# A change to a kernel

A Trainium2 kernel in raw Bass. Each change is traced through the code before it is run; then its result is given, and at the end why.

## The inputs

The reference program's inputs, by name, type and shape:

~~~text
x: float32 [2, 256, 256]
ctx_1024: float32 [2, 4096, 256]
mask_1x1xSxS2_bk1: bool [1, 1, 256, 4096]
L0_xattn_w_q: float32 [256, 256]
L0_xattn_b_q: float32 [256]
L0_xattn_w_k: float32 [256, 256]
L0_xattn_b_k: float32 [256]
L0_xattn_w_v: float32 [256, 256]
L0_xattn_b_v: float32 [256]
L0_xattn_w_o: float32 [256, 256]
L0_xattn_b_o: float32 [256]
L0_attn_Wq: float32 [256, 256]
L0_attn_Wk: float32 [256, 256]
L0_attn_Wv: float32 [512, 256]
L0_attn_Wg: float32 [512, 256]
L0_attn_Wo: float32 [256, 512]
L0_attn_gnorm_w: float32 [128]
L0_ffn_gate_w: float32 [256, 8]
L0_ffn_gate_b: float32 [8]
L0_ffn_expert_w: float32 [8, 256, 256]
L0_ffn_expert_b: float32 [8, 256]
~~~

## The kernel

This version passes the check below. Parts that the changes do not touch are left out, as marked.

~~~python
from contextlib import ExitStack, contextmanager
import numpy as np
import concourse.bass as bass
from concourse import mybir
F32 = mybir.dt.float32
BF16 = mybir.dt.bfloat16
I32 = mybir.dt.int32
U8 = mybir.dt.uint8
U16 = mybir.dt.uint16
ALU = mybir.AluOpType
ACT = mybir.ActivationFunctionType
AXX = mybir.AxisListType.X
AXXY = mybir.AxisListType.XY
P = 128
NB = 2
NQ = 256
D = 256
NKEY = 4096
NBLK = NKEY // P
NH, DK = 16, 16
QT = NQ // P
TT = NB * QT
KIN = D // P
KB = 7
CH = KB * P
HC = CH // 2
G = 4
NG = NH // G
STAGES = NB * NG
E1 = DK + 1
PADV = 32
VROW = NH * E1 + PADV - E1
NCH = 5
W0_OWN = NBLK - KB * (NCH - 1)
K_PART = (0, 1, 2, 0, 1, 0)
Q_PART = (0, 0, 0, 1, 1, 2)
NPROD = len(K_PART)
MROW = NPROD * DK
KROWS = MROW + 3
HF = P // DK
# ... lines 41 to 45 left out
NE = 8
# ... lines 47 to 49 left out
TILES = QT * G
NT = STAGES * TILES
# ... lines 52 to 58 stand in the diff
    for m in range(NT):
        st, i = divmod(m, TILES)
# ... lines 61 to 63 left out
TILE_STEP = tile_steps()
TILES_AT = {n: [m for m in range(NT) if TILE_STEP[m] == n] for n in range(-1, NU)}
# ... lines 66 to 75 stand in the diff
    XB_USES += [("rows", ROWS_AT[n_])] if n_ in ROWS_AT and ROWS_AT[n_] > 1 else []
# ... lines 77 to 90 stand in the diff
         ("y", 2), ("y", 3), ("w", 1), ("n3", 2), ("n3", 3), ("w", 2), ("w", 3)]
SIDES = [("ro", 0), ("ro", 1), ("logit", 0), ("logit", 1), ("bias", 0), ("ro", 2), ("ro", 3), ("bias", 1),
         ("logit", 2), ("logit", 3), ("bias", 2), ("bias", 3)]
TURN_AT = {what: n for n, what in enumerate(TURNS)}
SIDE_AT = {what: n for n, what in enumerate(SIDES)}
TB, SIDE = 0, 2
AT_BANKS = (0, 1, 5, 6)
# ... lines 98 to 101 left out
PAIR_BANKS = (5, 6, 1, 7)
RET_BANKS = (1, 7, 3, 4)
class Chunk:
    def __init__(self, sems, it, loop):
        self.sems, self.it, self.loop = sems, it, loop
    def __getitem__(self, name):
        return self.sems[name]
    def at(self, name, n):
        return self.sems[name], (self.it * PER[name] + n if self.loop else n)
def build(nc, a):
    with ExitStack() as ctx:
# ... lines 113 to 116 left out
        ident = sb("ident", [P, P])
        identb = sb("identb", [P, P], BF16)
        ones = sb("ones", [P, P])
        onesb = sb("onesb", [3, 512], BF16)
        x_in = sb("x_in", [P, TT, D])
        xbo = sb("xbo", [P, TT, D])
        xn = sb("xn", [P, TT, D])
        xnT = sb("xnT", [P, KIN, TT * P])
        wq = sb("wq", [P, KIN, D])
        wk = sb("wk", [P, KIN, D])
        wv = sb("wv", [P, KIN, D])
        wo = sb("wo", [P, KIN, D])
        bq = sb("bq", [P, KIN])
        bq4 = sb("bq4", [P, KIN])
        bk = sb("bk", [P, KIN])
        bv = sb("bv", [P, KIN])
        bo_row = sb("bo_row", [P, D])
# ... lines 134 to 140 left out
        index = sb("index", [1, NCH])
        code = sb("code", [1, 2, NCH])
        blocks = sb("blocks", [P, NBLK])
        flags = sb("flags", [P, 2, NBLK])
        wnd = sb("wnd", [1, 12, NCH])
        first_of = sb("first_of", [1, NCH])
        chunk_list = sb("chunk_list", [1, NCH], I32)
        n_more = sb("n_more", [1, 1], I32)
        only_first = sb("only_first", [1, 1], I32)
        pad_row = sb("pad_row", [1, NCH])
# ... lines 151 to 157 left out
        ctxT = sb("ctxT", [P, NB, KIN, CH])
# ... lines 159 to 162 left out
        kpart = sb("kpart", [P, KIN, 3, CH], BF16)
        kstack = sb("kstack", [P, NB, NH, CH], BF16)
        qstack = sb("qstack", [P, NH, NB, NQ], BF16)
        vals = sb("vals", [P, NB, KB, VROW])
# ... lines 167 to 178 left out
        stats = sb("stats", [P, TT, 6])
# ... lines 180 to 195 left out
        qpart = prob_room[:, 0:KIN * 3 * TT * P // 2].bitcast(BF16).rearrange("p (f c t) -> p f c t", f=KIN, c=3)
        q_rest = prob_room[:, KIN * 3 * TT * P // 2:KIN * 3 * TT * P // 2 + KIN * TT * P].rearrange("p (f t) -> p f t", f=KIN)
        ctx_loop = w_late[:, 0:NB * KIN * CH].rearrange("p (b f k) -> p b f k", b=NB, f=KIN)
# ... lines 199 to 215 left out
        at_tok = late2[:, 0:TT * D].rearrange("p (t c) -> p t c", t=TT)
        y_tok = late2[:, 1024:1024 + TT * NV].rearrange("p (t c) -> p t c", t=TT)
# ... lines 218 to 224 stand in the diff
            dve_post out_written settled windows_added""".split()
        s = {n: sem(n) for n in names}
        mask_loaded = [sem(f"mask_loaded{t}") for t in range(QT)]
        last = Chunk({n: sem(n) for n in PER}, 0, False)
        loop_sems = {n: sem(f"loop_{n}") for n in PER}
        block = ctx.enter_context(nc.Block())
        def settle(eng):
# ... lines 232 to 242 stand in the diff
        def _(sp):
# ... lines 244 to 256 stand in the diff
                sp.dma_start(mask_k[:, :, :], a["maskT"][bass.ds(first * P, CH), :].rearrange("(t p) q -> p t q", p=P)
# ... lines 258 to 312 stand in the diff
            loops_done(sp, more)
            settle(sp)
            load_masks(last, first)
            window(last, True)
            for t in range(TT):
                sp.wait_ge(s["pair_read"], NE * (t + 1))
                sp.dma_start(a["out"][t * P:(t + 1) * P, :], x_in[:, t, :]).then_inc(s["out_written"], 16)
            sp.wait_ge(s["out_written"], 16 * TT)
        @block.gpsimd
        def _(pool):
            constants = ((onesb[:, :], 1.0), (ones[:, :], 1.0), (acc[:, :, :, :], 0.0), (mrun[:, :, :], FLOOR_NEG), (vals[:, :, :, :], 1.0))
# ... lines 324 to 330 stand in the diff
                pool.tensor_copy(pad[:, :], which).then_inc(c["pad_taken"], 1)
                pool.wait_ge(*c.at("pad_taken", 1))
# ... lines 333 to 335 left out
                pool.wait_ge(*c.at("k_cut", 2))
                settle(pool)
                for kt in range(1, KB):
                    keys = slice(kt * P, (kt + 1) * P)
# ... lines 340 to 346 left out
            def window(c, late):
                for st in range(STAGES):
                    pool.wait_ge(*c.at("alpha_ready", st + 1))
                    settle(pool)
                    pool.tensor_tensor(acc[:, st, :, :], acc[:, st, :, :],
# ... lines 352 to 358 stand in the diff
                hide_rest(c, pads[:, bass.ds(c.it + 1, 1)])
                window(c, False)
                settle(pool)
            hide_rest(last, pads[:, 0:1])
# ... lines 363 to 388 stand in the diff
                if n >= 2:
                    if c.loop:
                        settle(pe)
                    pe.wait_ge(*release(c, *PAIRS[n - 2]))
# ... lines 393 to 442 stand in the diff
                    pe.wait_ge(*c.at("hide_first", 2))
                    if masked:
                        pe.wait_ge(*c.at("hide_rest", 1))
                pair = take_pair(c, "m", m)
                h = G * g + j
                for half_ in range(2):
                    out = bank[:, pair + half_, 0:HC]
                    hides = masked or half_ == 0
                    mm = pe.matmul(out, qstack[0:MROW, h, b, qt * P:(qt + 1) * P], kstack[0:MROW, b, h, half_ * HC:(half_ + 1) * HC],
                                   start=True, stop=not hides, skip_group_check=True)
                    if masked:
                        mm = pe.matmul(out, identb[:, :], hide_q[:, qt, half_ * HC:(half_ + 1) * HC], start=False, stop=True, skip_group_check=True)
                    elif half_ == 0:
                        pe.matmul(out[:, 0:P], identb[:, :], hide_q[:, qt, 0:P], start=False, stop=True, skip_group_check=True)
                mm.then_inc(c["max_ready"], 1)
            def take_last_bank(c, kind, st):
                n = XB_AT[kind, st]
                if n:
                    if c.loop:
                        settle(pe)
                    kind, st = XB_USES[n - 1]
                    pe.wait_ge(*c.at("mrows_ready" if kind == "rows" else "combined", st + 1))
            def turn_rows(c, st):
                pe.wait_ge(*c.at("max_cut", st + 1))
                take_last_bank(c, "rows", st)
                for qt in range(QT):
                    mm = pe.transpose(xbank_b[0:3 * G, qt * P:(qt + 1) * P],
                                      mpart[:, st % 2, qt, :, :].rearrange("p c h -> p (c h)"), identb[:, :])
                mm.then_inc(c["rows_turned"], 1)
            def turn_outputs(c, st):
                pe.wait_ge(*c.at("outT_ready", st + 1))
                take_last_bank(c, "out", st)
                for qt in range(QT):
                    mm = pe.transpose(bank[:, XB, qt * P:(qt + 1) * P], outT[:, st % 2, qt * P:(qt + 1) * P], ident[:, :])
                mm.then_inc(c["out_turned"], 1)
            def scores(c, u, jj, masked):
                st, kt = divmod(u, KB)
                b, g = divmod(st, NG)
                n = 2 * u + jj
# ... lines 482 to 488 stand in the diff
                    h = G * g + 2 * jj + hh
                    mm = pe.matmul(out[:, hh * NQ:(hh + 1) * NQ], kstack[0:KROWS, b, h, kt * P:(kt + 1) * P], qstack[0:KROWS, h, b, :],
                                   start=(hh == 0 or not hides), stop=not hides, skip_group_check=True)
                if hides:
                    mm = pe.matmul(out, identb[:, :], hide_k[:, kt, :].unsqueeze(1).to_broadcast([P, 2, NQ]),
                                   start=False, stop=True, skip_group_check=True)
                mm.then_inc(c["score_ready"], 1)
            def weighted(c, u):
# ... lines 497 to 501 left out
                for j in range(G):
                    e = (G * g + j) * E1
                    mm = pe.matmul(bank[32 * j:32 * j + PADV, OB, 0:NQ], vals[:, b, kt, e:e + PADV],
                                   prob[:, (2 * u + j // 2) % PROBS, (j % 2) * NQ:(j % 2 + 1) * NQ], start=(kt == 0), stop=(kt == KB - 1),
# ... lines 506 to 529 stand in the diff
                    st, kt = divmod(n, KB)
# ... lines 531 to 536 left out
                    if tiles:
                        max_tile(c, tiles.pop(0), masked)
# ... lines 539 to 545 stand in the diff
                    if n in ROWS_AT:
                        turn_rows(c, ROWS_AT[n])
                    if tail and n == AT_TURNED:
                        pe.wait_ge(*c.at("max_read", NT))
# ... lines 550 to 736 left out
            for pr in range(1, 4):
# ... lines 738 to 765 stand in the diff
                act.wait_ge(*c.at("k_ready", n + 1))
                if n >= 2:
                    if c.loop:
                        settle(act)
                    act.wait_ge(*c.at(f"k_stacked{n - 2}", 96))
# ... lines 771 to 794 stand in the diff
                    if c.loop:
                        settle(act)
                    act.wait_ge(*c.at(f"mrows_loaded{st % 2}", 16 * (st // 2)))
                act.copy(mrows[:, st % 2, :], xbank_b[0:3 * G, 0:NQ]).then_inc(c["mrows_ready"], 1)
                act.wait_ge(*c.at("diff_ready", st + 1))
# ... lines 800 to 804 left out
            def outputs_out(c, st):
                act.wait_ge(*c.at("prob_used", KB * (st + 1)))
# ... lines 807 to 810 left out
                act.copy(outT[:, st % 2, :], bank[:, OB, 0:NQ]).then_inc(c["outT_ready"], 1)
            def exps(c, n):
                u, jj = divmod(n, 2)
                act.wait_ge(*c.at("score_ready", n + 1))
                if jj == 0 and u >= 3:
                    if c.loop:
# ... lines 817 to 823 stand in the diff
                assert TURNS[len(takes)] == (kind, t)
                act.wait_ge(s["turned"], len(takes) + 1)
                act.activation(out, src, ACT.Identity if "bias" in how else ACT.Copy, **how).then_inc(s["turn_taken"], 1)
# ... lines 827 to 829 left out
            def take_at(t):
                act.wait_ge(s["turned"], TURN_AT["at", t] + 1)
                act.activation(xnT[:, 0, t * P:(t + 1) * P], bank[:, turn_bank("at", t), 0:P], ACT.Identity, bias=bv[:, 0:1]).then_inc(s["at_half"], 1)
# ... lines 833 to 847 stand in the diff
                    if n and n % KB == 0:
# ... lines 849 to 854 stand in the diff
                        take_at(1)
# ... lines 856 to 860 left out
            def take_v(t):
                act.wait_ge(s["proj_ready"], 3 * t + 2)
                act.copy(v_tok[:, t, :], bank[:, 3, :]).then_inc(s["v_taken"], 1)
# ... lines 864 to 921 left out
        def _(dve):
# ... lines 923 to 928 left out
            def pre(ins, wait=True):
                then("dve_pre", ins, wait)
# ... lines 931 to 942 left out
            def normalize(which, src, tiles, done, between=()):
                t0, m = tiles[0], len(tiles)
                for t in tiles:
                    then(which, dve.bn_aggr(moments[:, t, :], stats[:, t, :]), t == tiles[-1])
                then(which, dve.tensor_scalar(nw[:, 0, 0:m], moments[:, t0:t0 + m, 1], EPS, None, ALU.add))
                rsqrt(which, nw[:, 0, 0:m], nw[:, 1, 0:m], nw[:, 2, 0:m], nw[:, 3, 0:m], between)
                for t in tiles:
                    dve.tensor_scalar(xn[:, t, :], src[:, t, :], moments[:, t, 0:1], nw[:, 3, t - t0:t - t0 + 1],
                                      ALU.subtract, ALU.mult).then_inc(s[done], 1)
            def layernorms(which, src, tiles, done, between=()):
                for t in tiles:
                    then(which, dve.bn_stats(stats[:, t, :], src[:, t, :]), t == tiles[-1])
                normalize(which, src, tiles, done, between)
# ... lines 956 to 961 stand in the diff
            starts = code[:, 1, :]
# ... lines 963 to 968 left out
            pre(dve.tensor_tensor(sums3.rearrange("p (c k) -> p c k", c=NBLK), quads[:, :, 0, :], quads[:, :, 1, :], ALU.add))
# ... lines 970 to 978 stand in the diff
                return row[:, 0:W0_OWN], row[:, W0_OWN:].rearrange("p (w k) -> p w k", k=KB)
            low, rest = windows_of(0)
            pre(dve.tensor_reduce(wnd[:, 0, 0:1], low, AXX, ALU.max), False)
            pre(dve.tensor_reduce(wnd[:, 0, 1:NCH], rest, AXX, ALU.max))
# ... lines 983 to 1006 stand in the diff
                def link(ins, wait=True):
                    done[0] += 1
                    ins.then_inc(c["dve_chain"], 1)
                    if wait:
                        dve.wait_ge(*c.at("dve_chain", done[0]))
                def keys_cut(n):
                    f = n % KIN
                    pair = A0 + 2 * (PAIR_AT["k", n] % 2)
                    rest = k_rest[:, n % 2, :]
                    dve.wait_ge(*c.at("k_hi", n + 1))
# ... lines 1017 to 1032 stand in the diff
                    dve.wait_ge(*c.at("max_ready", m + 1))
                    dve.tensor_reduce(cneg[:, st % 2, i:i + 1], bank[:, pair:pair + 2, 0:HC], AXXY, ALU.max, negate=True).then_inc(c["max_read"], 1)
                    if i == TILES - 1:
                        dve.wait_ge(*c.at("max_read", m + 1))
                        new_maximum(st)
                def new_maximum(st):
# ... lines 1039 to 1045 left out
                    dve.tensor_tensor(mdiff[:, st % 2, :], mnew[:, :], mrun[:, st, :], ALU.subtract).then_inc(c["diff_ready"], 1)
# ... lines 1047 to 1051 left out
                    link(dve.tensor_tensor(mrest[:, :, :], mv, mp[:, :, 0, :], ALU.subtract), wait=False)
                    link(dve.tensor_tensor(mp[:, :, 1, :], mv, mp[:, :, 0, :], ALU.subtract))
                    dve.tensor_tensor(mp[:, :, 2, :], mrest[:, :, :], mp[:, :, 1, :], ALU.subtract).then_inc(c["max_cut"], 1)
                    dve.wait_ge(*c.at("diff_ready", st + 1))
                    link(dve.tensor_copy(mrun[:, st, :], mnew[:, :]))
                def combine(st):
                    dve.wait_ge(*c.at("scaled", st + 1))
                    if c.loop:
                        settle(dve)
                    dve.wait_ge(*c.at("out_turned", st + 1))
# ... lines 1062 to 1081 stand in the diff
                    if n in OUT_AT:
                        combine(OUT_AT[n])
# ... lines 1084 to 1269 left out
~~~

## The check

Each version is built for the chip and then run in the instruction-level simulator with its race detector on. The run must end, and the outputs must be finite and agree with the reference within bounds. A version can fail by a data race, a semaphore race, a deadlock, NaN or inf, wrong values, a read of memory that it has not written, or a refusal by the build. The simulator fills memory that was never written with NaN and refuses most reads of bytes that still belong to an earlier tile.

## Change 1, to the kernel above

~~~diff
--- before.py
+++ after.py
@@ -52,7 +52,7 @@
 NU = STAGES * KB
 NVP = 4
 PROBS = 6
-WARM_UP = 24
+WARM_UP, WARM_AGAIN, WARM_LAST = 12, 6, 12
 FIRST_TILES = 12
 def tile_steps():
     out = []
@@ -66,10 +66,12 @@
 LAST_TILE = [TILE_STEP[st * TILES + TILES - 1] for st in range(STAGES)]
 ROWS_AT = {LAST_TILE[st] + 3: st for st in range(1, STAGES)}
 OUT_AT = {KB * (st + 1) + 1: st for st in range(STAGES - 1)}
-FIRST = [("k", 0), ("q", 0), ("k", 1)] + [("m", m) for m in range(8)] + [("k", 2), ("m", 8), ("m", 9), ("k", 3)]
-PAIRS = FIRST + [("m", m) for m in range(10, NT)]
+LATER = {4: ("k", 3), 14: ("v", 0), 18: ("v", 1)}
+PAIRS = [("k", 0), ("k", 1)] + [("m", m) for m in range(8)] + [("k", 2)] + [("m", m) for m in range(8, FIRST_TILES)]
+for n_ in range(NU):
+    PAIRS += [("m", m) for m in TILES_AT[n_]] + ([LATER[n_]] if n_ in LATER else [])
 PAIR_AT = {what: n for n, what in enumerate(PAIRS)}
-A0, S0, OB, XB = 0, 4, 6, 7
+A0, QB, S0, OB, XB = 0, 2, 4, 6, 7
 XB_USES = [("rows", 0), ("rows", 1)]
 for n_ in range(NU):
     XB_USES += [("out", OUT_AT[n_])] if n_ in OUT_AT else []
@@ -77,14 +79,14 @@
 XB_USES += [("out", STAGES - 1)]
 XB_AT = {what: n for n, what in enumerate(XB_USES)}
 AT_TURNED = 46
-DVE_CHAIN = 6 + 5 * STAGES
-PER = {"k_ready": 4, "k_hi": 4, "k_taken": 4, "k_cut": 4, "xnT_ready": 1, "xnT_evac": 2, "q_ready": KIN, "q_hi": KIN,
-       "q_taken": KIN, "q_cut": KIN, "v_ready": 8, "v_evac": 8, "max_ready": NT, "max_read": NT, "diff_ready": STAGES,
+DVE_CHAIN = 5 * STAGES
+PER = {"k_ready": 4, "k_hi": 4, "k_taken": 4, "k_mid": 4, "k_cut": 4, "v_ready": NVP + 2, "v_evac": NVP + 2,
+       "max_ready": NT, "max_read": NT, "diff_ready": STAGES,
        "max_cut": STAGES, "alpha_ready": STAGES, "rows_turned": STAGES, "mrows_ready": STAGES, "score_ready": 2 * NU,
        "prob_ready": 2 * NU, "prob_used": NU, "outT_ready": STAGES, "out_turned": STAGES, "scaled": STAGES,
        "combined": STAGES, "hide_first": 2, "hide_rest": 1, "pad_taken": 1, "masks_loaded": 32, "ctx_loaded0": 16, "ctx_loaded1": 16,
        "mrows_loaded0": 8 * STAGES, "mrows_loaded1": 8 * STAGES,
-       "k_stacked0": 96, "k_stacked1": 96, "k_stacked2": 96, "k_stacked3": 96, "q_stacked0": 96, "q_stacked1": 96,
+       "k_stacked0": 96, "k_stacked1": 96, "k_stacked2": 96, "k_stacked3": 96,
        "dve_chain": DVE_CHAIN}
 TURNS = [("at", 0), ("at", 1), ("n2", 0), ("n2", 1), ("at", 2), ("at", 3), ("qk", 0), ("n2", 2), ("qk", 1),
          ("n2", 3), ("qk", 2), ("qk", 3), ("y", 0), ("y", 1), ("n3", 0), ("n3", 1), ("w", 0),
@@ -218,7 +220,7 @@
         bank = ctx.enter_context(nc.psum_tensor("bank", [P, 8, 512], F32))
         xbank_b = bank[:, XB, :].bitcast(BF16)
         names = """x_loaded index_loaded wk_loaded wq_loaded wv_loaded w_loaded wo_loaded late_loaded const_ready ident_ready ones_loaded
-            wq_ready dve_pre xn_ready seen_ready seen_summed list_ready clear_ready pad_ready pad_spread pad_copied
+            bias_loaded wq_ready xnT_ready xnT_evac q_ready q_hi q_taken q_mid q_cut q_stacked0 q_stacked1 rest_ready dve_pre xn_ready seen_ready seen_summed list_ready clear_ready pad_ready pad_spread pad_copied
             xbo_ready at_ready at_half o_ready x1_taken n2_ready n3_ready turned turn_taken
             proj_ready v_taken tanh_ready rope_read rope_ready gated_ready att_ready att_done ret_ready
             sq_ready y_ready side_ready side_taken neg_max exp_ready w_ready pair_ready pair_read
@@ -232,11 +234,10 @@
             eng.sem_inc(s["settled"], 1)
         @contextmanager
         def each_window(eng, count):
-            with eng.Fori(0, 2) as twos:
-                with eng.If(twos * 2 < count):
-                    with eng.Fori(0, 2) as ones_:
-                        with eng.If(twos * 2 + ones_ < count):
-                            yield Chunk(loop_sems, twos * 2 + ones_, True)
+            with eng.If(count > 0):
+                with eng.Fori(0, NCH - 1) as it:
+                    with eng.If(it < count):
+                        yield Chunk(loop_sems, it, True)
         def loops_done(eng, count):
             eng.wait_ge(s["windows_added"], count + 1)
         @block.sync
@@ -244,13 +245,16 @@
             for t in range(QT):
                 sp.dma_start(mask_all[:, t, :], a["mask"][t * P:(t + 1) * P, :]).then_inc(mask_loaded[t], 16)
             sp.dma_start(index[:, :], a["index"]).then_inc(s["index_loaded"], 16)
+            sp.dma_start(bq[:, :], a["bq"]).then_inc(s["bias_loaded"], 16)
+            sp.dma_start(bk[:, :], a["bk"]).then_inc(s["bias_loaded"], 16)
+            sp.dma_start(wk[:, :, :], a["wk"].rearrange("(c p) n -> p c n", p=P)).then_inc(s["wk_loaded"], 16)
             sp.wait_ge(s["const_ready"], 1)
             sp.dma_start(kstack[MROW:KROWS, :, :, :].rearrange("r b h k -> r (b h k)").rearrange("r (n k) -> r n k", k=512),
                          onesb[:, :].unsqueeze(1).to_broadcast([3, NB * NH * CH // 512, 512])).then_inc(s["ones_loaded"], 16)
-            def load_ctx(c, first, tile):
-                for b in range(NB):
-                    sp.dma_start(tile[:, b, :, :], a["ctxT"][b, :, bass.ds(first * P, CH)].rearrange("(f p) k -> p f k", p=P)
-                                 ).then_inc(c[f"ctx_loaded{b}"], 16)
+            sp.dma_start(wv[:, :, :], a["wv"].rearrange("(c p) n -> p c n", p=P)).then_inc(s["wv_loaded"], 16)
+            def load_ctx(c, b, first, tile):
+                sp.dma_start(tile[:, b, :, :], a["ctxT"][b, :, bass.ds(first * P, CH)].rearrange("(f p) k -> p f k", p=P)
+                             ).then_inc(c[f"ctx_loaded{b}"], 16)
             def load_masks(c, first):
                 sp.dma_start(mask_q[:, :, :], a["mask"][:, bass.ds(first * P, CH)].rearrange("(t p) k -> p t k", p=P)
                              ).then_inc(c["masks_loaded"], 16)
@@ -258,55 +262,67 @@
                              ).then_inc(c["masks_loaded"], 16)
             def stack_keys(c, n):
                 b, f = divmod(n, KIN)
-                sp.wait_ge(*c.at("k_cut", n + 1))
-                for i, part in enumerate(K_PART):
-                    sp.dma_start(kstack[DK * i:DK * (i + 1), b, f * HF:(f + 1) * HF, :], kpart[:, f, part, :]).then_inc(c[f"k_stacked{n}"], 16)
-            def stack_queries(c, f):
-                sp.wait_ge(*c.at("q_cut", f + 1))
-                for i, part in enumerate(Q_PART):
-                    sp.dma_start(qstack[DK * i:DK * (i + 1), f * HF:(f + 1) * HF, :, :].rearrange("r h b q -> r h (b q)"),
-                                 qpart[:, f, part, :]).then_inc(c[f"q_stacked{f}"], 16)
+                for part, ready in enumerate(("k_hi", "k_mid", "k_cut")):
+                    sp.wait_ge(*c.at(ready, n + 1))
+                    for i in range(NPROD):
+                        if K_PART[i] == part:
+                            sp.dma_start(kstack[i:MROW:NPROD, b, f * HF:(f + 1) * HF, :], kpart[:, f, part, :]).then_inc(c[f"k_stacked{n}"], 16)
+            def stack_queries(f):
+                for part, ready in enumerate(("q_hi", "q_mid", "q_cut")):
+                    sp.wait_ge(s[ready], f + 1)
+                    for i in range(NPROD):
+                        if Q_PART[i] == part:
+                            sp.dma_start(qstack[i:MROW:NPROD, f * HF:(f + 1) * HF, :, :].rearrange("r h b q -> r h (b q)"),
+                                         qpart[:, f, part, :]).then_inc(s[f"q_stacked{f}"], 16)
             def load_rows(c, st):
                 b, g = divmod(st, NG)
                 sp.wait_ge(*c.at("mrows_ready", st + 1))
                 sp.dma_start(qstack[MROW:KROWS, G * g:G * g + G, b, :], mrows[:, st % 2, :]).then_inc(c[f"mrows_loaded{st % 2}"], 16)
             def window(c, late):
                 stack_keys(c, 0)
-                stack_queries(c, 0)
                 stack_keys(c, 1)
-                stack_queries(c, 1)
                 if late:
                     sp.dma_start(w_ret[:, :, :], a["w_ret"].rearrange("(c p) n -> p c n", p=P)).then_inc(s["late_loaded"], 16)
                     sp.dma_start(w_reto[:, :, :], a["w_reto"].rearrange("(c p) n -> p c n", p=P)).then_inc(s["late_loaded"], 16)
                 load_rows(c, 0)
                 stack_keys(c, 2)
+                load_rows(c, 1)
                 stack_keys(c, 3)
-                load_rows(c, 1)
+                load_rows(c, 2)
                 if late:
+                    sp.dma_start(wo[:, :, :], a["wo"].rearrange("(c p) n -> p c n", p=P)).then_inc(s["wo_loaded"], 16)
+                    sp.dma_start(bv[:, :], a["bv"]).then_inc(s["wo_loaded"], 16)
                     sp.dma_start(w_gate[:, :, :], a["w_gate"].rearrange("(c p) n -> p c n", p=P)).then_inc(s["late_loaded"], 16)
                     sp.dma_start(b_exp[:, :], a["b_exp"]).then_inc(s["late_loaded"], 16)
                     sp.dma_start(rope[:, :, :, :], a["rope"]).then_inc(s["late_loaded"], 16)
                     sp.dma_start(decay[:, :, :], a["decay"]).then_inc(s["late_loaded"], 16)
                     sp.dma_start(gn[:, :], a["gn"].rearrange("(p a) -> p a", a=1)).then_inc(s["late_loaded"], 16)
                     sp.dma_start(gb_row[:, :], a["gb"].rearrange("(a n) -> a n", a=1).to_broadcast([P, NE])).then_inc(s["late_loaded"], 16)
+                load_rows(c, 3)
+                load_rows(c, 4)
+                if late:
                     sp.wait_ge(*c.at("k_taken", 4))
-                    sp.wait_ge(*c.at("v_evac", 8))
+                    sp.wait_ge(*c.at("v_evac", NVP + 2))
                     sp.dma_start(w_exp[0], a["w_exp"][:, 0:P, :].rearrange("e p n -> p e n")).then_inc(s["late_loaded"], 16)
                     sp.wait_ge(*c.at("k_stacked2", 96))
                     sp.wait_ge(*c.at("k_stacked3", 96))
                     sp.dma_start(w_exp[1], a["w_exp"][:, P:2 * P, :].rearrange("e p n -> p e n")).then_inc(s["late_loaded"], 16)
-                for st in range(2, STAGES):
+                for st in range(5, STAGES):
                     load_rows(c, st)
             sp.wait_ge(s["list_ready"], 1)
             first = sp.value_load(chunk_list[0:1, 0:1], min_val=0, max_val=NBLK - KB)
-            load_ctx(last, first, ctxT)
-            sp.wait_ge(s["list_ready"], 3)
+            load_ctx(last, 0, first, ctxT)
+            stack_queries(0)
+            load_ctx(last, 1, first, ctxT)
+            stack_queries(1)
+            sp.wait_ge(s["rest_ready"], 1)
             more = sp.value_load(n_more[0:1, 0:1], min_val=0, max_val=NCH - 1)
             with each_window(sp, more) as c:
                 loops_done(sp, c.it)
                 settle(sp)
                 nxt = sp.value_load(chunk_list[0:1, bass.ds(c.it + 1, 1)], min_val=0, max_val=NBLK - KB)
-                load_ctx(c, nxt, ctx_loop)
+                for b in range(NB):
+                    load_ctx(c, b, nxt, ctx_loop)
                 load_masks(c, nxt)
                 window(c, False)
                 settle(sp)
@@ -324,7 +340,7 @@
             for where, value in constants:
                 pool.memset(where, value).then_inc(s["const_ready"], 1)
             pool.wait_ge(s["const_ready"], 5)
-            pool.wait_ge(s["list_ready"], 3)
+            pool.wait_ge(s["list_ready"], 2)
             more = pool.value_load(n_more[0:1, 0:1], min_val=0, max_val=NCH - 1)
             pool.wait_ge(s["pad_copied"], 1)
             def hide_rest(c, which):
@@ -352,7 +368,7 @@
                                        alpha[:, st % 4, :].unsqueeze(2).to_broadcast([P, TILES, E1]), ALU.mult).then_inc(c["scaled"], 1)
                     if late and st == 2:
                         pool.wait_ge(s["w_loaded"], 16)
-                        pool.wait_ge(s["x_loaded"], 16 * TT)
+                        pool.wait_ge(s["x_loaded"], 16)
                         for t in range(TT):
                             pool.tensor_tensor(xbo[:, t, :], x_in[:, t, :], bo_row[:, :], ALU.add).then_inc(s["xbo_ready"], 1)
             with each_window(pool, more) as c:
@@ -363,26 +379,40 @@
             window(last, True)
         @block.tensor
         def _(pe):
+            def warm_up(count):
+                for _ in range(count):
+                    pe.matmul(bank[:, A0 + 1, 0:P], ones[:, :], ones[:, :], start=True, stop=True)
             pe.wait_ge(s["const_ready"], 2)
-            pe.wait_ge(s["ident_ready"], 16 + 1)
-            for _ in range(WARM_UP):
-                pe.matmul(bank[:, OB, 0:P], ident[:, :], ident[:, :], start=True, stop=True)
+            warm_up(WARM_UP)
+            pe.wait_ge(s["ident_ready"], 16)
+            for t in range(TT):
+                pe.wait_ge(s["xn_ready"], t + 1)
+                for f in range(KIN):
+                    mm = pe.transpose(bank[:, S0 + f, t * P:(t + 1) * P], xn[:, t, f * P:(f + 1) * P], ident[:, :])
+            mm.then_inc(s["xnT_ready"], 1)
+            warm_up(WARM_AGAIN)
+            pe.wait_ge(s["wq_ready"], 2)
+            pe.wait_ge(s["xnT_evac"], KIN)
+            def queries(f):
+                for i in range(KIN):
+                    mm = pe.matmul(bank[:, QB + f, :], wq[:, i, f * P:(f + 1) * P], xnT[:, i, :], start=(i == 0), stop=(i == KIN - 1))
+                mm.then_inc(s["q_ready"], 1)
+            queries(0)
             pe.wait_ge(s["seen_ready"], 2)
             pe.matmul(bank[0:1, XB, 0:2 * NBLK], ones[:, 0:1], flags[:, :, :].rearrange("p a b -> p (a b)"),
                       start=True, stop=True).then_inc(s["seen_summed"], 1)
-            for _ in range(WARM_UP):
-                pe.matmul(bank[:, OB, 0:P], ident[:, :], ident[:, :], start=True, stop=True)
-            pe.wait_ge(s["list_ready"], 3)
+            queries(1)
+            pe.wait_ge(s["list_ready"], 2)
             more = pe.value_load(n_more[0:1, 0:1], min_val=0, max_val=NCH - 1)
+            pe.wait_ge(s["pad_ready"], 1)
+            pe.matmul(bank[:, OB, 0:NCH], ones[0:1, :], pad_row[:, :], start=True, stop=True).then_inc(s["pad_spread"], 1)
             pe.wait_ge(s["clear_ready"], 1)
             clear = pe.value_load(only_first[0:1, 0:1], min_val=0, max_val=1)
-            pe.wait_ge(s["pad_ready"], 1)
-            pe.matmul(bank[:, OB, 0:NCH], ones[0:1, :], pad_row[:, :], start=True, stop=True).then_inc(s["pad_spread"], 1)
             def release(c, kind, n):
                 if kind == "k":
                     return c.at("k_taken", n + 1)
-                if kind == "q":
-                    return c.at("q_taken", KIN)
+                if kind == "v":
+                    return c.at("v_evac", NVP + n + 1)
                 return c.at("max_read", n + 1)
             def take_pair(c, kind, n):
                 n = PAIR_AT[kind, n]
@@ -393,50 +423,39 @@
                 return A0 + 2 * (n % 2)
             def keys(c, n, tile):
                 b, f = divmod(n, KIN)
-                pe.wait_ge(s["wk_loaded"], 32)
+                pe.wait_ge(s["wk_loaded"], 16)
                 pe.wait_ge(*c.at(f"ctx_loaded{b}", 16))
                 pair = take_pair(c, "k", n)
+                if n == 1:
+                    pe.wait_ge(s["q_taken"], KIN)
                 for h in range(2):
                     for i in range(KIN):
                         mm = pe.matmul(bank[:, pair + h, 0:HC], wk[:, i, f * P:(f + 1) * P], tile[:, b, i, h * HC:(h + 1) * HC],
                                        start=(i == 0), stop=(i == KIN - 1))
                 mm.then_inc(c["k_ready"], 1)
-            def queries(c):
-                for t in range(TT):
-                    pe.wait_ge(s["xn_ready"], t + 1)
-                    for f in range(KIN):
-                        mm = pe.transpose(bank[:, S0 + f, t * P:(t + 1) * P], xn[:, t, f * P:(f + 1) * P], ident[:, :])
-                mm.then_inc(c["xnT_ready"], 1)
-                pe.wait_ge(s["wq_ready"], 1)
-                pair = take_pair(c, "q", 0)
-                pe.wait_ge(*c.at("xnT_evac", KIN))
-                for f in range(KIN):
+            def value_blocks(c, b, blocks, out, tile):
+                for k in blocks:
                     for i in range(KIN):
-                        mm = pe.matmul(bank[:, pair + f, :], wq[:, i, f * P:(f + 1) * P], xnT[:, i, :], start=(i == 0), stop=(i == KIN - 1))
-                    mm.then_inc(c["q_ready"], 1)
+                        mm = pe.matmul(out[:, (k - blocks[0]) * D:(k - blocks[0] + 1) * D], tile[:, b, i, k * P:(k + 1) * P], wv[:, i, :],
+                                       start=(i == 0), stop=(i == KIN - 1))
+                mm.then_inc(c["v_ready"], 1)
             def values(c, n, tile):
-                b, k2 = divmod(n, NVP)
-                pe.wait_ge(*c.at(f"ctx_loaded{b}", 16))
                 if n == 0:
                     pe.wait_ge(s["wv_loaded"], 16)
+                    pe.wait_ge(s["xnT_evac"], KIN)
                 if n >= 2:
-                    if c.loop:
-                        settle(pe)
                     pe.wait_ge(*c.at("v_evac", n - 1))
-                for k in range(2 * k2, min(2 * k2 + 2, KB)):
-                    for i in range(KIN):
-                        mm = pe.matmul(bank[:, S0 + n % 2, (k % 2) * D:(k % 2 + 1) * D], tile[:, b, i, k * P:(k + 1) * P], wv[:, i, :],
-                                       start=(i == 0), stop=(i == KIN - 1))
-                mm.then_inc(c["v_ready"], 1)
+                value_blocks(c, 0, range(2 * n, min(2 * n + 2, KB)), bank[:, S0 + n % 2, :], tile)
+            def later_values(c, n, tile):
+                pair = take_pair(c, "v", n)
+                value_blocks(c, 1, range(4 * n, min(4 * n + 4, KB)), bank[:, pair:pair + 2, :].rearrange("p b k -> p (b k)"), tile)
             def max_tile(c, m, masked):
                 st, i = divmod(m, TILES)
                 b, g = divmod(st, NG)
                 qt, j = divmod(i, G)
                 if i == 0:
+                    pe.wait_ge(s[f"q_stacked{g // 2}"], 96)
                     pe.wait_ge(*c.at(f"k_stacked{2 * b + g // 2}", 96))
-                    if c.loop:
-                        settle(pe)
-                    pe.wait_ge(*c.at(f"q_stacked{g // 2}", 96))
                     if c.loop:
                         settle(pe)
                 if m == 0:
@@ -482,7 +501,7 @@
                 if n >= 2:
                     pe.wait_ge(*c.at("prob_ready", n - 1))
                 else:
-                    pe.wait_ge(*c.at("v_evac", 2 * NVP))
+                    pe.wait_ge(*c.at("v_evac", NVP))
                 out = bank[:, S0 + jj, :]
                 hides = masked or kt == 0
                 for hh in range(2):
@@ -506,24 +525,20 @@
                                    tile_position=(0, 32 * j), skip_group_check=True)
                 mm.then_inc(c["prob_used"], 1)
             def window(c, tile, masked, tail):
+                if tail:
+                    warm_up(WARM_LAST)
                 keys(c, 0, tile)
-                queries(c)
                 keys(c, 1, tile)
                 values(c, 0, tile)
                 values(c, 1, tile)
-                for n in range(4):
-                    max_tile(c, 2 * n, masked)
-                    max_tile(c, 2 * n + 1, masked)
-                    values(c, 2 + n, tile)
-                values(c, 6, tile)
+                values(c, 2, tile)
+                values(c, 3, tile)
+                for m in range(8):
+                    max_tile(c, m, masked)
+                keys(c, 2, tile)
                 turn_rows(c, 0)
-                keys(c, 2, tile)
-                max_tile(c, 8, masked)
-                max_tile(c, 9, masked)
-                values(c, 7, tile)
-                keys(c, 3, tile)
-                max_tile(c, 10, masked)
-                max_tile(c, 11, masked)
+                for m in range(8, FIRST_TILES):
+                    max_tile(c, m, masked)
                 pe.wait_ge(s["pad_copied"], 1)
                 pe.wait_ge(s["ones_loaded"], 16)
                 for n in range(NU):
@@ -539,7 +554,12 @@
                     scores(c, n, 1, masked)
                     for m in tiles:
                         max_tile(c, m, masked)
+                    if n in LATER:
+                        kind, i = LATER[n]
+                        (keys if kind == "k" else later_values)(c, i, tile)
                     if n:
+                        if n == NU // NB + 1:
+                            pe.wait_ge(*c.at("v_evac", NVP + 2))
                         weighted(c, n - 1)
                     if n in OUT_AT:
                         turn_outputs(c, OUT_AT[n])
@@ -738,28 +758,27 @@
                 pair(3, pr)
         @block.scalar
         def _(act):
-            for t in range(TT):
-                act.dma_start(x_in[:, t, :], a["x"][t * P:(t + 1) * P, :]).then_inc(s["x_loaded"], 16)
+            act.dma_start(x_in[:, :, :], a["x"].rearrange("(t p) c -> p t c", p=P)).then_inc(s["x_loaded"], 16)
             act.dma_start(ident[:, :], a["ident"]).then_inc(s["ident_ready"], 16)
-            act.dma_start(bk[:, :], a["bk"]).then_inc(s["wk_loaded"], 16)
-            act.dma_start(wk[:, :, :], a["wk"].rearrange("(c p) n -> p c n", p=P)).then_inc(s["wk_loaded"], 16)
-            act.dma_start(bq[:, :], a["bq"]).then_inc(s["wq_loaded"], 16)
             act.dma_start(wq[:, :, :], a["wq"].rearrange("(c p) n -> p c n", p=P)).then_inc(s["wq_loaded"], 16)
-            act.dma_start(wv[:, :, :], a["wv"].rearrange("(c p) n -> p c n", p=P)).then_inc(s["wv_loaded"], 16)
+            act.dma_start(bo_row[:, :], a["bo"].rearrange("(a n) -> a n", a=1).to_broadcast([P, D])).then_inc(s["w_loaded"], 16)
             act.wait_ge(s["ident_ready"], 16)
             act.copy(identb[:, :], ident[:, :]).then_inc(s["ident_ready"], 1)
-            act.dma_start(bo_row[:, :], a["bo"].rearrange("(a n) -> a n", a=1).to_broadcast([P, D])).then_inc(s["w_loaded"], 16)
-            act.dma_start(wo[:, :, :], a["wo"].rearrange("(c p) n -> p c n", p=P)).then_inc(s["wo_loaded"], 16)
-            act.dma_start(bv[:, :], a["bv"]).then_inc(s["wo_loaded"], 16)
-            act.wait_ge(s["wq_loaded"], 32)
+            act.wait_ge(s["bias_loaded"], 32)
+            act.wait_ge(s["wq_loaded"], 16)
             act.mul(bq4[:, :], bq[:, :], DK ** -0.5).then_inc(s["wq_ready"], 1)
             act.mul(wq[:, :, :], wq[:, :, :], DK ** -0.5).then_inc(s["wq_ready"], 1)
             act.wait_ge(s["wq_ready"], 2)
+            act.wait_ge(s["xnT_ready"], 1)
+            for f in range(KIN):
+                act.copy(xnT[:, f, :], bank[:, S0 + f, :]).then_inc(s["xnT_evac"], 1)
+            for f in range(KIN):
+                act.wait_ge(s["q_ready"], f + 1)
+                act.activation(qpart[:, f, 0, :], bank[:, QB + f, :], ACT.Identity, bias=bq4[:, f:f + 1]).then_inc(s["q_hi"], 1)
             act.wait_ge(s["pad_spread"], 1)
             act.copy(pads[:, :], bank[:, OB, 0:NCH]).then_inc(s["pad_copied"], 1)
-            act.wait_ge(s["list_ready"], 3)
+            act.wait_ge(s["list_ready"], 2)
             more = act.value_load(n_more[0:1, 0:1], min_val=0, max_val=NCH - 1)
-            act.wait_ge(s["wk_loaded"], 32)
             act.wait_ge(s["const_ready"], 5)
             def keys_high(c, n):
                 f = n % KIN
@@ -771,24 +790,20 @@
                 pair = A0 + 2 * (PAIR_AT["k", n] % 2)
                 act.activation(kpart[:, f, 0, :].rearrange("p (h k) -> p h k", h=2), bank[:, pair:pair + 2, 0:HC], ACT.Identity,
                                bias=bk[:, f:f + 1]).then_inc(c["k_hi"], 1)
-            def queries_high(c):
-                act.wait_ge(*c.at("xnT_ready", 1))
-                for f in range(KIN):
-                    act.copy(xnT[:, f, :], bank[:, S0 + f, :]).then_inc(c["xnT_evac"], 1)
-                pair = A0 + 2 * (PAIR_AT["q", 0] % 2)
-                for f in range(KIN):
-                    act.wait_ge(*c.at("q_ready", f + 1))
-                    act.activation(qpart[:, f, 0, :], bank[:, pair + f, :], ACT.Identity, bias=bq4[:, f:f + 1]).then_inc(c["q_hi"], 1)
             def hide_first(c):
                 act.wait_ge(*c.at("masks_loaded", 32))
                 act.activation(hide_q[:, :, 0:P], mask_q[:, :, 0:P], ACT.Copy, scale=HIDDEN).then_inc(c["hide_first"], 1)
                 act.activation(hide_k[:, 0, :], mask_k[:, 0, :], ACT.Copy, scale=HIDDEN).then_inc(c["hide_first"], 1)
             def values_out(c, n):
-                b, k2 = divmod(n, NVP)
-                nk = min(2, KB - 2 * k2)
                 act.wait_ge(*c.at("v_ready", n + 1))
-                act.copy(vals[:, b, 2 * k2:2 * k2 + nk, 0:NH * E1].rearrange("p k (h e) -> p k h e", e=E1)[:, :, :, 0:DK],
-                         bank[:, S0 + n % 2, 0:nk * D].rearrange("p (k h d) -> p k h d", k=nk, h=NH)).then_inc(c["v_evac"], 1)
+                if n < NVP:
+                    b, blocks, src = 0, range(2 * n, min(2 * n + 2, KB)), bank[:, S0 + n % 2, :]
+                else:
+                    pair = A0 + 2 * (PAIR_AT["v", n - NVP] % 2)
+                    b, blocks, src = 1, range(4 * (n - NVP), min(4 * (n - NVP) + 4, KB)), bank[:, pair:pair + 2, :].rearrange("p b k -> p (b k)")
+                nk = len(blocks)
+                act.copy(vals[:, b, blocks[0]:blocks[0] + nk, 0:NH * E1].rearrange("p k (h e) -> p k h e", e=E1)[:, :, :, 0:DK],
+                         src[:, 0:nk * D].rearrange("p (k h d) -> p k h d", k=nk, h=NH)).then_inc(c["v_evac"], 1)
             def rows_out(c, st):
                 act.wait_ge(*c.at("rows_turned", st + 1))
                 if st >= 2:
@@ -817,7 +832,8 @@
                         settle(act)
                     act.wait_ge(*c.at("prob_used", u - 2))
                 if n == 0:
-                    act.wait_ge(*c.at("q_stacked1", 96))
+                    act.wait_ge(s["q_stacked0"], 96)
+                    act.wait_ge(s["q_stacked1"], 96)
                 act.activation(prob[:, n % PROBS, :], bank[:, S0 + jj, :], ACT.Exp).then_inc(c["prob_ready"], 1)
             takes = []
             def take_turn(kind, t, out, src, **how):
@@ -833,15 +849,12 @@
                 take_turn("at", t, xnT[:, 1, t * P:(t + 1) * P], bank[:, turn_bank("at", t), P:2 * P], bias=bv[:, 1:2])
             def window(c, tail):
                 keys_high(c, 0)
-                queries_high(c)
                 keys_high(c, 1)
                 hide_first(c)
-                for n in range(7):
+                for n in range(NVP):
                     values_out(c, n)
+                keys_high(c, 2)
                 rows_out(c, 0)
-                keys_high(c, 2)
-                values_out(c, 7)
-                keys_high(c, 3)
                 for n in range(NU):
                     exps(c, 2 * n)
                     exps(c, 2 * n + 1)
@@ -849,6 +862,9 @@
                         outputs_out(c, n // KB - 1)
                     if n in ROWS_AT:
                         rows_out(c, ROWS_AT[n])
+                    if n - 1 in LATER:
+                        kind, i = LATER[n - 1]
+                        (keys_high if kind == "k" else values_out)(c, i if kind == "k" else NVP + i)
                     if tail and n == AT_TURNED + 1:
                         act.wait_ge(s["wo_loaded"], 32)
                         take_at(0)
@@ -956,6 +972,8 @@
                 dve.wait_ge(s[done], tiles[-1] + 1)
             dve.sem_inc(s["windows_added"], 1)
             pre(dve.memset(wnd[:, :, :], 1.0), False)
+            dve.wait_ge(s["x_loaded"], 16)
+            layernorms("dve_pre", x_in, range(TT), "xn_ready")
             dve.wait_ge(s["index_loaded"], 16)
             pre(dve.tensor_scalar(code[:, 0, :], index[:, :], float(KB), float(W0_OWN + 1 - KB), ALU.mult, ALU.add))
             pre(dve.tensor_scalar(code[:, 1, :], code[:, 0, :], 1.0, None, ALU.max))
@@ -970,9 +988,6 @@
             pre(dve.tensor_reduce(blocks[:, :], sums3.rearrange("p (c k) -> p c k", c=NBLK), AXX, ALU.add))
             dve.tensor_scalar(flags[:, 0, :], blocks[:, :], ALL_HIDDEN - 0.5, None, ALU.is_lt).then_inc(s["seen_ready"], 1)
             dve.tensor_scalar(flags[:, 1, :], blocks[:, :], 0.5, None, ALU.is_gt).then_inc(s["seen_ready"], 1)
-            dve.wait_ge(s["x_loaded"], 16 * TT)
-            for t in range(TT):
-                pre(dve.bn_stats(stats[:, t, :], x_in[:, t, :]), t == TT - 1)
             dve.wait_ge(s["seen_summed"], 1)
             def windows_of(kind):
                 row = bank[0:1, XB, kind * NBLK:(kind + 1) * NBLK]
@@ -983,24 +998,32 @@
             pre(dve.scalar_tensor_tensor(wnd[:, 1, :], wnd[:, 0, :], 0.5, starts, ALU.is_gt, ALU.mult))
             pre(dve.tensor_reduce(first_of[:, 0:1], wnd[:, 1, :], AXX, ALU.max))
             dve.tensor_scalar(chunk_list[:, 0:1], first_of[:, 0:1], 1.0, 0.0, ALU.subtract, ALU.max).then_inc(s["list_ready"], 1)
-            for r in range(1, NCH):
-                pre(dve.scalar_tensor_tensor(wnd[:, 1 + r, :], wnd[:, r, :], first_of[:, r - 1:r], wnd[:, r, :], ALU.is_lt, ALU.mult))
-                pre(dve.tensor_reduce(first_of[:, r:r + 1], wnd[:, 1 + r, :], AXX, ALU.max))
-            dve.tensor_scalar(chunk_list[:, 1:NCH], first_of[:, 1:NCH], 1.0, 0.0, ALU.subtract, ALU.max).then_inc(s["list_ready"], 1)
-            pre(dve.tensor_scalar(wnd[:, 7, 0:NCH - 1], first_of[:, 1:NCH], 0.5, None, ALU.is_gt))
-            pre(dve.tensor_reduce(wnd[:, 11, 0:1], wnd[:, 7, 0:NCH - 1], AXX, ALU.add))
-            dve.tensor_copy(n_more[:, :], wnd[:, 11, 0:1]).then_inc(s["list_ready"], 1)
-            normalize("dve_pre", x_in, range(TT), "xn_ready")
+            pre(dve.tensor_scalar(wnd[:, 7, :], wnd[:, 0, :], 0.5, None, ALU.is_gt))
+            pre(dve.tensor_reduce(wnd[:, 11, 0:1], wnd[:, 7, :], AXX, ALU.add))
+            pre(dve.tensor_scalar(wnd[:, 11, 1:2], wnd[:, 11, 0:1], 1.0, 0.0, ALU.subtract, ALU.max))
+            dve.tensor_copy(n_more[:, :], wnd[:, 11, 1:2]).then_inc(s["list_ready"], 1)
+            dve.scalar_tensor_tensor(pad_row[:, :], index[:, :], wnd[:, 11, 1:2], wnd[:, 7, 0:1].to_broadcast([1, NCH]),
+                                     ALU.is_equal, ALU.mult).then_inc(s["pad_ready"], 1)
             low, rest = windows_of(1)
             pre(dve.tensor_reduce(wnd[:, 8, 1:NCH], rest[:, :, 1:KB], AXX, ALU.max))
             pre(dve.scalar_tensor_tensor(wnd[:, 9, :], starts, first_of[:, 0:1], wnd[:, 8, :], ALU.is_equal, ALU.mult))
             pre(dve.tensor_reduce(wnd[:, 10, 0:1], wnd[:, 9, :], AXX, ALU.max))
             dve.tensor_scalar(only_first[:, :], wnd[:, 10, 0:1], 0.5, None, ALU.is_lt).then_inc(s["clear_ready"], 1)
-            dve.tensor_scalar(pad_row[:, :], first_of[:, :], 1.0, None, ALU.is_equal).then_inc(s["pad_ready"], 1)
-            dve.wait_ge(s["list_ready"], 3)
+            dve.wait_ge(s["wq_ready"], 1)
+            for f in range(KIN):
+                dve.wait_ge(s["q_hi"], f + 1)
+                dve.scalar_tensor_tensor(q_rest[:, f, :], bank[:, QB + f, :], bq4[:, f:f + 1], qpart[:, f, 0, :],
+                                         ALU.add, ALU.subtract).then_inc(s["q_taken"], 1)
+                dve.wait_ge(s["q_taken"], f + 1)
+                dve.tensor_copy(qpart[:, f, 1, :], q_rest[:, f, :]).then_inc(s["q_mid"], 1)
+                dve.wait_ge(s["q_mid"], f + 1)
+                dve.tensor_tensor(qpart[:, f, 2, :], q_rest[:, f, :], qpart[:, f, 1, :], ALU.subtract).then_inc(s["q_cut"], 1)
+            for r in range(1, NCH):
+                pre(dve.scalar_tensor_tensor(wnd[:, 1 + r, :], wnd[:, r, :], first_of[:, r - 1:r], wnd[:, r, :], ALU.is_lt, ALU.mult))
+                pre(dve.tensor_reduce(first_of[:, r:r + 1], wnd[:, 1 + r, :], AXX, ALU.max))
+            dve.tensor_scalar(chunk_list[:, 1:NCH], first_of[:, 1:NCH], 1.0, 0.0, ALU.subtract, ALU.max).then_inc(s["rest_ready"], 1)
+            dve.wait_ge(s["list_ready"], 2)
             more = dve.value_load(n_more[0:1, 0:1], min_val=0, max_val=NCH - 1)
-            dve.wait_ge(s["wk_loaded"], 32)
-            dve.wait_ge(s["wq_ready"], 2)
             dve.wait_ge(s["const_ready"], 5)
             def window(c, tail):
                 done = [0]
@@ -1017,16 +1040,9 @@
                     dve.scalar_tensor_tensor(rest.rearrange("p (h k) -> p h k", h=2), bank[:, pair:pair + 2, 0:HC], bk[:, f:f + 1],
                                              kpart[:, f, 0, :].rearrange("p (h k) -> p h k", h=2), ALU.add, ALU.subtract).then_inc(c["k_taken"], 1)
                     dve.wait_ge(*c.at("k_taken", n + 1))
-                    link(dve.tensor_copy(kpart[:, f, 1, :], rest))
+                    dve.tensor_copy(kpart[:, f, 1, :], rest).then_inc(c["k_mid"], 1)
+                    dve.wait_ge(*c.at("k_mid", n + 1))
                     dve.tensor_tensor(kpart[:, f, 2, :], rest, kpart[:, f, 1, :], ALU.subtract).then_inc(c["k_cut"], 1)
-                def queries_cut(f):
-                    pair = A0 + 2 * (PAIR_AT["q", 0] % 2)
-                    dve.wait_ge(*c.at("q_hi", f + 1))
-                    dve.scalar_tensor_tensor(q_rest[:, f, :], bank[:, pair + f, :], bq4[:, f:f + 1], qpart[:, f, 0, :],
-                                             ALU.add, ALU.subtract).then_inc(c["q_taken"], 1)
-                    dve.wait_ge(*c.at("q_taken", f + 1))
-                    link(dve.tensor_copy(qpart[:, f, 1, :], q_rest[:, f, :]))
-                    dve.tensor_tensor(qpart[:, f, 2, :], q_rest[:, f, :], qpart[:, f, 1, :], ALU.subtract).then_inc(c["q_cut"], 1)
                 def take_maximum(m):
                     st, i = divmod(m, TILES)
                     pair = A0 + 2 * (PAIR_AT["m", m] % 2)
@@ -1062,20 +1078,17 @@
                     dve.tensor_tensor(acc[:, st, :, :], acc[:, st, :, :],
                                       bank[:, XB, 0:NQ].rearrange("p (i e) -> p i e", e=PADV)[:, :, 0:E1], ALU.add).then_inc(c["combined"], 1)
                 keys_cut(0)
-                queries_cut(0)
-                queries_cut(1)
                 keys_cut(1)
                 for m in range(8):
                     take_maximum(m)
                 keys_cut(2)
-                take_maximum(8)
-                take_maximum(9)
-                keys_cut(3)
-                take_maximum(10)
-                take_maximum(11)
+                for m in range(8, FIRST_TILES):
+                    take_maximum(m)
                 for n in range(NU):
                     for m in TILES_AT[n]:
                         take_maximum(m)
+                    if n in LATER and LATER[n][0] == "k":
+                        keys_cut(LATER[n][1])
                     if tail and n == AT_TURNED - 3:
                         dve.wait_ge(*c.at("combined", NG))
                         attention_tokens(0)
~~~

### Trace

1. The diff, in order.
- Constants: `WARM_UP, WARM_AGAIN, WARM_LAST`. `LATER` places k3 at step 4, v0 at 14 and v1 at 18. `PAIRS` is rebuilt without "q". `QB = 2`. `DVE_CHAIN` loses 6, and `PER` loses the query counts and sets v to 6.
- Semaphores: query names become one-shot. `bias_loaded` and `rest_ready` are new.
- `each_window`: one loop of 4 inside `If(count > 0)`.
- SP: bq, bk, wk, wv, wo and bv move here. The stacking DMAs start per part, to rows `i:MROW:NPROD`. Queries are stacked once. `load_rows` is reordered.
- Pool: `list_ready` 2, `x_loaded` 16.
- PE: warm-ups in bank 1, queries before the list, batch 1 values in pairs.
- ACT: xnT and q_hi before the list, `values_out` in two forms, new order.
- DVE: layernorm first, new `n_more` and `pad_row`, query cut once, `k_mid`.

2. Pair numbering. k0 is 0 (banks 0,1), k1 is 1 (banks 2,3), m0 to m7 are 2 to 9, k2 is 10, m8 to m11 are 11 to 14. PE issues keys 0, keys 1, tiles 0 to 7, keys 2, tiles 8 to 11, then each step's tiles followed by `LATER`. That is the list's order, and "v" is released by `v_evac` at `NVP + n + 1`. The numbering agrees.

3. Banks 2 and 3 hold the queries. Does keys(1) overwrite them early? It runs `pe.wait_ge(s["q_taken"], KIN)`. DVE takes each bank only after `q_hi`, so both reads precede count 2. Banks 4 and 5 hold xnT, and `values(0)` waits for `xnT_evac` 2. Scores 0 and 1 wait for `v_evac` 4, the last read of banks 4 and 5 by the first four value copies.

4. Warm-up bank 1. `ones` is the second memset, met by `const_ready` 2. Before the last window, could DVE still read bank 1 from a loop window? Stage 7 scores needed its rows, which needed `max_cut` 8 and hence all tile reads, so PE has already passed those reads.

5. Bank 7. The flag sum is written once and read by both `windows_of` calls, and PE waits for `clear_ready` before `turn_rows`. Bank 6 is covered by `pad_copied`.

6. `identb`: PE now waits for 16 on `ident_ready`, while the bf16 copy raises it to 17. Is `identb` read unwritten? Its first reader is `max_tile(0)`, after `hide_first` 2. Those activations follow the copy on ACT. The Trainium skill's PSUM page calls the ScalarE and VectorE queues strict FIFO, so the later completion covers the copy. `n_more` read by SP after `rest_ready` rests on the same point for DVE.

7. `n_more`. Starts are max(7*index - 2, 1) = 1, 5, 12, 19, 26, all distinct. Seen windows minus one, clamped at 0, equals the old count of positive later entries. `pad_row` was `first_of == 1`. Window 0 has the lowest start, so when seen it sits at position seen-1, and `index == n_more` times `wnd[7][0]` gives the same row. With none seen both give zeros. Row 11 entry 1 and row 7 are waited on by `pre` first. `list_ready` now totals 2, and all printed waits use 2 or 1.

8. Stack rows. `kstack[i:96:6]` has 16 rows, as before, and the source is unchanged. Row i+6d holds K part `K_PART[i]` of dimension d, and the query stack uses row i+6d with `Q_PART[i]`. The contraction over rows 0:96 is the same sum reordered. Parts 0, 1, 2 give 3+2+1 = 6 DMAs, 96 increments. Is the partition step of 6 legal? It is in dim 0, and the DMA rule in the Trainium skill's DMA page concerns later dims. Matmuls still read contiguous rows.

9. `kpart` reuse. `keys_high(2)` waits for `k_stacked0` 96, which includes the DMA after `k_cut` 1, hence also DVE's reads. `k_rest[0]` at n=2 is ordered by `k_hi` 3 behind the same chain. `k_mid` replaces the link wait. `DVE_CHAIN` falls by four keys plus two queries = 6.

10. Query buffers: `prob` may overwrite `qpart` only after `q_stacked0` and `q_stacked1` reach 96. `q_stacked1` requires `q_cut` 2, so the `q_rest` reads are over. Every window reuses `qstack` rows 0 to 95, which no loop code writes.

11. Batch 1 values. v0 has blocks 0 to 3, 1024 columns; v1 has blocks 4 to 6, 768 columns. Each matmul covers 256 columns inside one bank. The second block's start clears bits of the first, but the first has finished accumulating. ACT's copy has `nk` 4 or 3, with the same number of dims. Stage 4 starts at u = 28, and at n = 29 PE waits for `v_evac` 6 before `weighted(28)`. ctx batch 1 was waited for in keys(2).

12. Deadlock around LATER. k3 is issued at PE step 4, and ACT takes it at the end of its step 5. Before that ACT needs score 11, and PE issues at most one tile before `scores(5,1)`. That tile's release is an earlier tile DVE has read. A second tile at step 5 waits for `k_taken` 4, which blocks only if ACT's step 5 first waits for `turn_rows`. The lines of `tile_steps` that fix this are left out. Tiles 12 to 15 at steps 0, 0, 1 and 1 would put rows at 4, and `AT_TURNED = 46` suits a last tile at 43, with rows at 4, 11, 18; steps 5, 15 and 19 then stay clear. `outputs_out` comes at 7, 14, 21, also clear. The printed lines show no cycle.

13. SP order. `load_rows(1)` precedes `stack_keys(3)`, which is first needed at stage 6. `load_rows(4)` precedes the `v_evac` 6 wait; v1 is evacuated at step 19, well before stage 5 needs rows at step 35. Nothing SP waits for depends on a later SP DMA.

14. Setup cycle. DVE needs PE's `seen_summed`; PE needs `xn_ready`, `wq_ready` 2, `xnT_evac`; ACT needs the SP biases and `xnT_ready`. DVE cuts queries only after `pad_ready` and `clear_ready`, so PE proceeds. bk reaches DVE through ACT's `bias_loaded` 32 and `k_hi`. x is one DMA, and both printed waits are 16.

15. The early ACT write of `qpart` now runs beside the mask scan. Whether `mask_all` or its scratch shares `prob_room` is on left-out lines, so it stays open. In `values` the removed settle stood between two waits, of which one is gone.

16. Weighing: no certain fault appears. The riskiest new access is keys(1) over the query banks, closed by `pe.wait_ge(s["q_taken"], KIN)`. Residual risks are hidden aliasing under the earlier queries and the unseen tile schedule. The forecast is a pass.

Verdict before the run: it passes the check (chance of passing: 70 in 100).

### Result

The version passed the check. It also gave the right result on a Trainium2 chip.

## Why change 1 passed

A near version failed with a data race:

~~~text
PsumBankConflict: PSUM bank conflict (core 0): PE WRITE(bank) and the earlier Activation READ(bank) both use PSUM bank 6, partitions 0-31, and nothing orders them: the earlier instruction is Activation instruction #12 and engine PE is only synchronized with Activation instructions through #9.
Prior Instruction I-4945 : ACT TensorCopy wait:S[pad_spread]>=1 out=[dt.float32@pads_set:[[5, 128], [1, 5]]] in=[dt.float32@bank_set+3072:[[4096, 128], [1, 5]]]  update:S[pad_copied]++1
[cut]
~~~

From that version to this one:

~~~diff
--- before.py
+++ after.py
@@ -369,5 +369,5 @@
                     if late and st == 2:
                         pool.wait_ge(s["w_loaded"], 16)
-                        pool.wait_ge(s["x_loaded"], 16 * TT)
+                        pool.wait_ge(s["x_loaded"], 16)
                         for t in range(TT):
                             pool.tensor_tensor(xbo[:, t, :], x_in[:, t, :], bo_row[:, :], ALU.add).then_inc(s["xbo_ready"], 1)
@@ -382,5 +382,5 @@
             def warm_up(count):
                 for _ in range(count):
-                    pe.matmul(bank[:, OB, 0:P], ones[:, :], ones[:, :], start=True, stop=True)
+                    pe.matmul(bank[:, A0 + 1, 0:P], ones[:, :], ones[:, :], start=True, stop=True)
             pe.wait_ge(s["const_ready"], 2)
             warm_up(WARM_UP)
@@ -424,5 +424,5 @@
             def keys(c, n, tile):
                 b, f = divmod(n, KIN)
-                pe.wait_ge(s["wk_loaded"], 32)
+                pe.wait_ge(s["wk_loaded"], 16)
                 pe.wait_ge(*c.at(f"ctx_loaded{b}", 16))
                 pair = take_pair(c, "k", n)
~~~

The change adds `warm_up(WARM_LAST)` at the head of the tail window. The pad matmul has just filled `bank[:, OB, 0:NCH]`, which ACT may still be copying to `pads`. PE waits for `pad_copied` only later in the window. The deciding rule, from the message and the Trainium skill's PSUM page, is that two engines on one bank and quadrant must be ordered.

The passing version is safe because warm-ups write `bank[:, A0 + 1, 0:P]`, bank 1. On the first pass nothing has read bank 1. After loop windows, `turn_rows` for stage 7 has waited for `max_cut` 8, behind all 64 tile reads, while pair releases and `v_evac` 6 cover the key and value reads.

The near version wrote `bank[:, OB, 0:P]`. Its message names bank 6 and ACT #12, the pad copy. Counting four DMAs, `identb`, two muls and two `xnT` copies gives #9, exactly the `xnT_evac` wait; two `q_hi` writes and the pad copy give #12. In the kernel before the change, the `OB` warm-ups stood before the pad matmul.

The near version's `wk_loaded` 32 and `x_loaded` 64 could never be met, since one DMA of 16 feeds each: likely hangs behind the conflict, not run.

The trace in hindsight. Step 4 decided it: it placed the warm-ups in bank 1 and asked about reads left from loop windows. Step 5 is thin: "Bank 6 is covered by `pad_copied`" holds for `weighted`, but that wait comes after the last warm-up, so bank 1 is what keeps the warm-up safe. Step 14 checked `x_loaded`; the matching `wk_loaded` 16 was not checked. Step 12 rested on the left-out `tile_steps` lines and guessed the rows at 4, 11, 18; step 15 left scratch aliasing open. The clean run settles both for the simulated input, with no hang and no race reported.

To carry over. When filler matmuls are added or moved, check the last reader of the bank they write on every path into them, and whether the wait covering that reader comes before them in PE's order, not merely later in the same window.
